# A change to a kernel

A Trainium2 kernel in raw Bass. Each change is traced through the code before it is run; then its result is given, and at the end why.

## The kernel

This version passes the check below. Parts that the changes do not touch are left out, as marked.

~~~python
from contextlib import ExitStack
import concourse.bass as bass
from concourse import mybir
ALU = mybir.AluOpType
ACT = mybir.ActivationFunctionType
F32 = mybir.dt.float32
F32R = mybir.dt.float32r
BF16 = mybir.dt.bfloat16
I32 = mybir.dt.int32
U32 = mybir.dt.uint32
AX_X = mybir.AxisListType.X
P = 128
EPS = 1e-5
NEG = -1e30
def bank_uses(short, pairs, banks):
    use, at = [], 0
    for is_short in short:
        for g in range(pairs):
            use.append(at)
            at += 1 if not is_short or g % 2 else 0
    last = {u: n for n, u in enumerate(use)}
    before = [last[u - banks] if u >= banks else last[at + u - banks] - len(use) for u in use]
    assert at % banks == 0
    return [u % banks for u in use], before
def attention_moe_kernel(nc, x, ctx, g_xattn, g_ffn, w_q, b_q, w_k, b_k, w_v, b_v, w_o, b_o,
                         gate_w, expert_w, out):
    B, T, D = x.shape
    E = gate_w.shape[0]
    HD = 16
    KD = D // P
    TT = T // P
    NT = B * TT
    PAIRS = P // (2 * HD)
    KB = 64
    NKB = T // KB
    TILES = KD * NKB * PAIRS
    BLOCKS = KD * NKB
    BANKS = 4
    RING = 4
    LAG = 3
    SCALE = HD ** -0.5
    STACK_DMAS = 2 * 2 * 4
    assert SCALE == 0.25 and KD == 2 and NKB == 8 and TT == 4 and E == 8 and B >= 3
    ROW = D + 4
    ID, MEAN, VAR, RSTD = D, D + 1, D + 2, D + 3
    SHIFT = MEAN
    REGION = B * T + P
    SLOTS = 8
    STEPS = -(-(NT + E) // SLOTS)
    GC = P // TT
    ROUTE_STEPS = 6
    ROUTED = STEPS * SLOTS
    KEY_BLOCKS = 0, 7, 1, 6, 2, 5, 3, 4
    SHORT = [T - KB * kb <= T // 2 for _ in range(KD) for kb in KEY_BLOCKS]
    BANK_OF, READ_BEFORE = bank_uses(SHORT, PAIRS, BANKS)
    AT_CTX = 0, 1
    AT_PROJ = (7, 9), (12, 15), (33, 36), (43, 46)
    AT_XHAT = 28, 24
    AT_V = (49, 52), (57, 60)
    AT_Y = (17, 19), (20, 23)
    AT_X1T = 29, 31
    AT_GATE, AT_LOGITS, AT_RANK = 37, 43, 51
    AT_ATTN = 43, 11
    AT_X_STATS = 8, 13, 15, 19
    AT_X_VAR = 22, 25
    AT_X1_STATS = 25, 26, 27, 29
    AT_X1_VAR = 31, 32
    LO_LATER = 3
    AT_IDENTITY = 8, 10
    AT_EXPERT = 22, 28, 33, 38, 44, 50, 55, 60
    EXPERT_BANK = 1, 0, 0, 0, 0, 1, 1, 1
    PROJ_BANK = 0, 1, 0, 0
    PROJ = ("k", 0), ("k", 1), ("q", 0), ("q", 1)
    def queries(kb):
        return T - KB * kb
    def natural(v):
        return v.rearrange("p (kb i) -> p kb i", i=KB)
    def split_order(v, j):
        if PROJ[j][0] == "k":
            return v.rearrange("p (i kb) -> p kb i", kb=NKB)
        return natural(v)
    with ExitStack() as es:
        def score_columns(n, width):
            half = T // 2 * (n % 2) if SHORT[n // PAIRS] else 0
            return scores_ps[:, BANK_OF[n], half:half + width]
        def sb(name, shape, dt=F32):
            return es.enter_context(nc.sbuf_tensor(name, shape, dt))
        def sem(name):
            return es.enter_context(nc.semaphore(name))
# ... lines 90 to 98 left out
        v_scaled = sb("v_scaled", [P, RING, PAIRS, 2 * HD])
        probs = sb("probs", [P, RING, PAIRS, T])
        neg_max = sb("neg_max", [P, RING, PAIRS])
        z_sum = sb("z_sum", [P, RING, PAIRS])
# ... lines 103 to 126 left out
        gateT = sb("gateT", [P, KD, GC])
        expert_rows = split[:].rearrange("p j h t -> p (j h t)").bitcast(F32).rearrange(
            "p (e d) -> p e d", d=D)
        expertT = sb("expertT", [P, KD, E, D])
        first_wins = sb("first_wins", [P, TT, E])
        x1_rows = sb("x1_rows", [P, TT, ROW])
        x1T = sb("x1T", [P, KD, T])
        gated_identity = xhat[:, 0:KD, :]
        gate_mean = sb("gate_mean", [E, 1])
        best = sb("best", [P, TT])
        ranked = sb("ranked", [P, TT, E])
        top_rank = sb("top_rank", [P, TT])
        onehot = sb("onehot", [P, TT, E], BF16)
        batch_seen = sb("batch_seen", [P, E], BF16)
        seen = sb("seen", [P, E], BF16)
        place = sb("place", [P, TT, E])
        dest_f = sb("dest_f", [P, TT])
        dest = sb("dest", [P, TT], U32)
        ids = sb("ids", [P, NT], U32)
        region_base = sb("region_base", [P, TT, E])
        earlier_bf = sb("earlier_bf", [P, P], BF16)
        ones_bf = sb("ones_bf", [P, P], BF16)
        padding = sb("padding", [P, ROW])
        thresholds = sb("thresholds", [1, E, NT])
        upto = sb("upto", [1, E, E])
        tile_no = sb("tile_no", [1, ROUTED, E])
        past = sb("past", [1, E, NT])
        tiles_of = sb("tiles_of", [1, E])
        tiles_upto = sb("tiles_upto", [1, E, E])
        ends = sb("ends", [1, E])
        logitsT = sb("logitsT", [P, P])
        ended = x1T[0:1, 0, 0:ROUTED * E].rearrange("p (r e) -> p r e", e=E)
        ended_tiles = x1T[0:1, 1, 0:ROUTED * E].rearrange("p (r e) -> p r e", e=E)
        expert_f = sb("expert_f", [1, ROUTED])
        first_tile = sb("first_tile", [1, ROUTED])
        in_region = sb("in_region", [1, ROUTED])
        row_f = sb("row_f", [1, ROUTED])
        tile_expert = sb("tile_expert", [1, ROUTED], I32)
        tile_row = sb("tile_row", [1, ROUTED], I32)
        pad_row = sb("pad_row", [1, E], I32)
        rows_in = sb("rows_in", [P, SLOTS, ROW])
        v_flat = v_rows[:].rearrange("p a k g d -> p (a k g d)")
        h_rows = v_flat[:, 0:SLOTS * D].rearrange("p (s d) -> p s d", d=D)
        hT = v_flat[:, SLOTS * D:(SLOTS + 4) * D].rearrange("p (s k t) -> p s k t", s=4, k=KD)
        scores_ps = es.enter_context(nc.psum_tensor("scores_ps", [P, BANKS, T], F32))
        attn_ps = es.enter_context(nc.psum_tensor("attn_ps", [P, KD, T], F32))
        misc_ps = es.enter_context(nc.psum_tensor("misc_ps", [P, 2, T], F32))
        split_dram = nc.dram_tensor("split_dram", [B, 4, 2, P, T], F32, kind="Internal").ap()
        regions = nc.dram_tensor("regions", [E * REGION + P, ROW], F32, kind="Internal").ap()
        wk_loaded = sem("wk_loaded")
        wq_loaded = sem("wq_loaded")
        wv_loaded = sem("wv_loaded")
        wo_loaded = sem("wo_loaded")
        gates_loaded = sem("gates_loaded")
        experts_in = sem("experts_in")
        x_loaded = sem("x_loaded")
        ctx_loaded = sem("ctx_loaded")
        consts_zeroed = sem("consts_zeroed")
        consts_ready = sem("consts_ready")
        kstack_zeroed = sem("kstack_zeroed")
        v_zeroed = sem("v_zeroed")
        gateT_zeroed = sem("gateT_zeroed")
        gates_ready = sem("gates_ready")
        wq_scaled = sem("wq_scaled")
        wo_scaled = sem("wo_scaled")
        ln_stats = sem("ln_stats")
        ln_mean_var = sem("ln_mean_var")
        ln_var_eps = sem("ln_var_eps")
        ln_rstd = sem("ln_rstd")
        x_centred = sem("x_centred")
        xhat_ready = sem("xhat_ready")
        resid_ready = sem("resid_ready")
        ctxT_filled = [sem(f"ctxT_filled{k}") for k in range(KD)]
        ctxT_copied = [sem(f"ctxT_copied{k}") for k in range(KD)]
        xhatT_filled = [sem(f"xhatT_filled{k}") for k in range(KD)]
        xhatT_copied = [sem(f"xhatT_copied{k}") for k in range(KD)]
        proj_filled = [sem(f"proj_filled_{a}{m}") for a, m in PROJ]
        proj_hi = [sem(f"proj_hi_{a}{m}") for a, m in PROJ]
        proj_lo = [sem(f"proj_lo_{a}{m}") for a, m in PROJ]
        split_stored = [sem(f"split_stored_{a}{m}") for a, m in PROJ]
        stack_loaded = [sem(f"stack_loaded{h}") for h in range(KD)]
        v_filled = [sem(f"v_filled{i}") for i in range(2)]
        v_copied = [sem(f"v_copied{i}") for i in range(2)]
        scores_done = sem("scores_done")
# ... lines 211 to 221 left out
        gateT_filled = sem("gateT_filled")
        gateT_copied = sem("gateT_copied")
        gate_step = sem("gate_step")
        gated_identity_zeroed = sem("gated_identity_zeroed")
        gated_identity_ready = sem("gated_identity_ready")
        shift_ready = sem("shift_ready")
        gate_centred = sem("gate_centred")
        x1T_filled = [sem(f"x1T_filled{k}") for k in range(KD)]
        x1T_copied = [sem(f"x1T_copied{k}") for k in range(KD)]
        x1_stats = sem("x1_stats")
        x1_mean_var = sem("x1_mean_var")
        x1_var_eps = sem("x1_var_eps")
        x1_rstd = sem("x1_rstd")
        logitsT_filled = sem("logitsT_filled")
        logitsT_copied = sem("logitsT_copied")
        logits_filled = sem("logits_filled")
        logits_read = sem("logits_read")
        route = sem("route")
        onehot_ready = sem("onehot_ready")
        rank_filled = sem("rank_filled")
        rank_read = sem("rank_read")
        seen_ready = sem("seen_ready")
        dest_ready = sem("dest_ready")
        regions_stored = sem("regions_stored")
        padding_ready = sem("padding_ready")
        padding_stored = sem("padding_stored")
        counts_filled = sem("counts_filled")
        plan = sem("plan")
        plan_ready = sem("plan_ready")
        tile_loaded = [sem(f"tile_loaded{s}") for s in range(SLOTS)]
        h_ready = sem("h_ready")
        hT_filled = sem("hT_filled")
        hT_copied = sem("hT_copied")
        expert_filled = sem("expert_filled")
        expert_read = [sem(f"expert_read{s}") for s in range(SLOTS)]
        row_stored = [sem(f"row_stored{s}") for s in range(SLOTS)]
        x_t = x.rearrange("b (t p) d -> b p t d", p=P)
        ctx_t = ctx.rearrange("b (t p) d -> b p t d", p=P)
        out_rows = out.rearrange("b t d -> (b t) d")
        y_banks = attn_ps[:, 1], misc_ps[:, 0]
        hT_banks = [scores_ps[:, i, 0:D] for i in range(4)]
        expert_banks = [attn_ps[:, 0, 0:D], attn_ps[:, 1, 0:D], misc_ps[:, 0, 0:D], misc_ps[:, 1, 0:D]]
        block = es.enter_context(nc.Block())
        @block.sync
        def _(sp):
            def on_all(v):
                return v.rearrange("(a n) -> a n", a=1).partition_broadcast(P)
            def load_x(c):
                sp.dma_start(x_ring[:, bass.ds(TT * (c % 4), TT), :],
                             x_t[bass.ds(c, 1)].rearrange("a p t d -> (a p) t d")).then_inc(x_loaded, 16)
            def load_ctx(c):
                sp.dma_start(ctx_in[:], ctx_t[bass.ds(c, 1)].rearrange("a p t d -> (a p) t d"))\
                    .then_inc(ctx_loaded, 16)
            def store_split(c, j):
                sp.wait_ge(proj_lo[j], c + 1)
                sp.wait_ge(proj_hi[j], c + 1)
                sp.dma_start(split_dram[bass.ds(c, 1), j].rearrange("a h p t -> (a p) h t"),
                             split[:, j].bitcast(F32)).then_inc(split_stored[j], 16)
            def load_stack(c, h, a, free=None, count=0):
                stack = (kstack, qstack)[a][h]
                sp.wait_ge(split_stored[2 * a + h], 16 * (c + 1))
                if free is not None:
                    sp.wait_ge(free, count)
                for head in range(2):
                    for prod in range(4):
                        part = prod % 2 if a == 0 else prod // 2
                        src = split_dram[bass.ds(c, 1), 2 * a + h, part].rearrange(
                            "a (g s d) t -> s (a d) g t", s=2, d=HD)[head]
                        row = 64 * head + HD * prod
                        dst = stack[row:row + HD, :, head, :] if a == 0 else stack[row:row + HD, :, :]
                        sp.dma_start(dst.bitcast(F32), src).then_inc(stack_loaded[h], 16)
            def load_bias(dst, v, done):
                for k in range(KD):
                    sp.dma_start(dst[:, k:k + 1], v.rearrange("(k p a) -> k p a", p=P, a=1)[k])\
                        .then_inc(done, 16)
            def load_weights(dst, w, done):
                sp.dma_start(dst[:], w.rearrange("(k p) n -> p k n", p=P)).then_inc(done, 16)
            load_ctx(0)
            load_bias(bk, b_k, wk_loaded)
            load_weights(wk, w_k, wk_loaded)
            load_x(0)
            load_bias(bq, b_q, wq_loaded)
# ... lines 304 to 356 left out
            def load_tile(i, s, first):
                at = sp.value_load(tile_row[0:1, bass.ds(SLOTS * i + s, 1)], min_val=0,
                                   max_val=E * REGION)
                if not first:
                    sp.wait_ge(row_stored[s], 16 * i)
                sp.dma_start(rows_in[:, s, :], regions[bass.ds(at, P), :]).then_inc(tile_loaded[s], 16)
            for s in range(SLOTS):
                load_tile(0, s, first=True)
            with sp.Fori(1, STEPS) as i:
                for s in range(SLOTS):
                    load_tile(i, s, first=False)
            for s in range(SLOTS):
                sp.wait_ge(row_stored[s], 16 * STEPS)
        @block.gpsimd
        def _(pool):
# ... lines 372 to 408 left out
            def rstd_of(c):
                pool.wait_ge(ln_var_eps, c + 1)
                nc.gpsimd.tensor_tensor(rstd[:], var_eps[:], minus_half[:], ALU.pow).then_inc(ln_rstd, 1)
            def x_row(c, t):
                return x_ring[:, bass.ds(TT * (c % 4) + t, 1), :].rearrange("p a d -> p (a d)")
            def centre(c, ts):
                if 0 in ts:
                    for k in range(KD):
                        pool.wait_ge(xhatT_filled[k], c)
                for t in ts:
                    last = nc.gpsimd.tensor_tensor(xhat[:, t, :], x_row(c, t),
                                                   mean_var[:, t, 0:1].to_broadcast([P, D]), ALU.subtract)
                if TT - 1 in ts:
                    last.then_inc(x_centred, 1)
            def normalise_x(c, ts):
                if 0 in ts:
                    pool.wait_ge(x_centred, c)
                    pool.wait_ge(ln_rstd, c + 1)
                for t in ts:
                    last = nc.gpsimd.tensor_tensor(xhat[:, t, :], xhat[:, t, :],
                                                   rstd[:, t:t + 1].to_broadcast([P, D]), ALU.mult)
                if TT - 1 in ts:
                    last.then_inc(xhat_ready, 1)
            def residual(c, ts):
                if 0 in ts:
                    pool.wait_ge(xhat_ready, c + 1)
                for t in ts:
                    last = nc.gpsimd.tensor_tensor(x_row(c, t), x_row(c, t), bo_all[:], ALU.add)
                if TT - 1 in ts:
                    last.then_inc(resid_ready, 1)
            def x1_rstd_of(c):
                pool.wait_ge(x1_var_eps, c + 1)
                nc.gpsimd.tensor_tensor(x1_rows[:, :, RSTD], x1_eps[:], minus_half[:], ALU.pow)\
                    .then_inc(x1_rstd, 1)
            def scatter(c, t):
                if t == 0:
                    pool.wait_ge(padding_ready, 1)
                    pool.wait_ge(dest_ready, c + 1)
                    pool.wait_ge(x1_rstd, c + 1)
                    pool.wait_ge(shift_ready, c + 1)
                nc.gpsimd.indirect_dma_start(
                    regions[:, :], bass.IndirectOffsetOnAxis(ap=dest[:, t:t + 1], axis=0),
                    x1_rows[:, t, :], None).then_inc(regions_stored, 16)
# ... lines 452 to 505 left out
            def store_tile(count, s):
                pool.wait_ge(padding_ready, 1)
                pool.wait_ge(expert_read[s], count)
                nc.gpsimd.indirect_dma_start(
                    out_rows, bass.IndirectOffsetOnAxis(ap=rows_in[:, s, ID:ID + 1].bitcast(U32), axis=0),
                    rows_in[:, s, 0:D], None, bounds_check=last_id, oob_is_err=False)\
                    .then_inc(row_stored[s], 16)
            last_id = nc.gpsimd.to_reg(B * T - 1)
            with pool.Fori(1, STEPS + 1) as count:
                for s in range(SLOTS):
                    store_tile(count, s)
        @block.tensor
        def _(pe):
            def transposes(bank, source, k):
                for t in range(TT):
                    last = nc.tensor.transpose(bank[:, P * t:P * (t + 1)],
                                               source[:, t, P * k:P * (k + 1)], identity[:])
                return last
            def transpose_ctx(c, k):
                if k == 0:
                    pe.wait_ge(ctx_loaded, 16 * (c + 1))
                    if not (isinstance(c, int) and c < 2):
                        pe.wait_ge(seen_ready, c - 1)
                    elif c == 1:
                        pe.wait_ge(proj_lo[3], c)
                transposes(misc_ps[:, k], ctx_in, k).then_inc(ctxT_filled[k], 1)
            def transpose_xhat(c, k):
                pe.wait_ge(xhat_ready, c + 1)
                if k == 1 or isinstance(c, int) and c < 2:
                    pe.wait_ge(proj_lo[k], c + 1)
                else:
                    pe.wait_ge(y_added[1], c - 1)
                transposes(misc_ps[:, k], xhat, k).then_inc(xhatT_filled[k], 1)
            def project(c, j, k):
                a, m = PROJ[j]
                src, w = (ctxT, wk) if a == "k" else (xhatT, wq)
                if k == 0:
                    for i in range(KD):
                        pe.wait_ge(ctxT_copied[i] if a == "k" else xhatT_copied[i], c + 1)
                    if j == 3:
                        pe.wait_ge(proj_lo[2], c + 1)
                half = nc.tensor.matmul(misc_ps[:, PROJ_BANK[j], :], w[:, k, P * m:P * (m + 1)], src[:, k, :],
                                        start=(k == 0), stop=(k == KD - 1))
                if k == KD - 1:
                    half.then_inc(proj_filled[j], 1)
            def project_v(c, i, t):
                if t == 0:
                    if i == 1:
                        pe.wait_ge(v_copied[0], c + 1)
                    elif not (isinstance(c, int) and c == 0):
                        pe.wait_ge(attn_copied[0], c)
                cols = slice(P * (2 * i + t), P * (2 * i + t + 1))
                for k in range(KD):
                    last = nc.tensor.matmul(attn_ps[:, 0, D * t:D * (t + 1)], ctxT[:, k, cols],
                                            wv[:, k, :], start=(k == 0), stop=(k == KD - 1))
                if t == 1:
                    last.then_inc(v_filled[i], 1)
            def project_out(c, i, t, bank_free=None, count=0):
# ... lines 564 to 570 left out
                for h in range(KD):
                    last = nc.tensor.matmul(y_banks[i][:, D * t:D * (t + 1)], attnT[:, h, cols],
                                            wo[:, h, :], start=(h == 0), stop=(h == KD - 1))
                if t == 1:
                    last.then_inc(y_filled[i], 1)
            def keys_of(h, g, kb):
                return kstack[h][:, g].rearrange("p s (i kb) -> p (s i) kb", kb=NKB)[:, :, kb]
            def transpose_x1(c, k, bank_free=None, count=0):
                for i in range(2):
                    pe.wait_ge(y_added[i], c + 1)
                if k == 1 and bank_free is not None:
                    pe.wait_ge(bank_free, count)
                transposes((attn_ps[:, 1], misc_ps[:, 1])[k], x1_rows, k).then_inc(x1T_filled[k], 1)
            def gate(c):
                for k in range(KD):
                    pe.wait_ge(x1T_copied[k], c + 1)
                for k in range(KD):
                    for t in range(TT):
                        last = nc.tensor.matmul(attn_ps[GC * t:GC * (t + 1), 1, 0:P], gateT[:, k, :],
                                                x1T[:, k, P * t:P * (t + 1)],
                                                start=(k == 0), stop=(k == KD - 1))
                last.then_inc(logitsT_filled, 1)
            def logits(c):
                pe.wait_ge(logitsT_copied, c + 1)
                last = nc.tensor.transpose(misc_ps[:, 1, 0:P], logitsT[:], identity[:])
                last.then_inc(logits_filled, 1)
            def ranks(c, bank_free, count):
                pe.wait_ge(bank_free, count)
                pe.wait_ge(onehot_ready, c + 1)
                pe.wait_ge(seen_ready, c + 1)
                out_all = misc_ps[:, 0, 0:TT * E]
                nc.tensor.matmul(out_all, earlier_bf[:], onehot[:].rearrange("p t e -> p (t e)"),
                                 start=True, stop=False)
                nc.tensor.matmul(out_all.rearrange("p (t e) -> p t e", t=TT), ones_bf[:],
                                 seen[:].unsqueeze(1).to_broadcast([P, TT, E]), start=False, stop=False)
                for t in range(TT - 1):
                    after = TT - 1 - t
                    last = nc.tensor.matmul(
                        misc_ps[:, 0, E * (t + 1):E * TT].rearrange("p (t e) -> p t e", t=after),
                        ones_bf[:], onehot[:, t:t + 1, :].to_broadcast([P, after, E]),
                        start=False, stop=(t == TT - 2))
                last.then_inc(rank_filled, 1)
            def transpose_expert(e):
                for k in range(KD):
                    for f in range(KD):
                        last = nc.tensor.transpose(
                            misc_ps[:, EXPERT_BANK[e], D * k + P * f:D * k + P * (f + 1)],
                            expert_rows[:, KD * e + f, P * k:P * (k + 1)], identity[:])
                last.then_inc(expertT_filled, 1)
            def score(b, n, first):
                blk, g = divmod(n, PAIRS)
                h, kb = blk // NKB, KEY_BLOCKS[blk % NKB]
                L = queries(kb)
                if kb == 0 and g == 0:
                    pe.wait_ge(stack_loaded[h], 16 * STACK_DMAS * (b + 1))
                for m in (n, n + 1):
                    if not (first and READ_BEFORE[m] < 0):
                        pe.wait_ge(exp_done, TILES * b + READ_BEFORE[m] + 1)
                    product = nc.tensor.matmul(score_columns(m, L), keys_of(h, m % PAIRS, kb),
                                               qstack[h][:, m % PAIRS, KB * kb:T],
                                               start=not (SHORT[blk] and m == n + 1), stop=False)
                if m % (NKB * PAIRS) == NKB * PAIRS - 1:
                    product.then_inc(half_scored[h], 1)
                if SHORT[blk]:
                    both = scores_ps[:, BANK_OF[n], :].rearrange("p (a q) -> p a q", a=2)[:, :, 0:KB]
                    nc.tensor.matmul(both, identity_bf[:],
                                     causal_bf[:].unsqueeze(1).to_broadcast([P, 2, KB]),
                                     start=False, stop=True).then_inc(scores_done, 2)
                else:
                    for m in (n, n + 1):
                        nc.tensor.matmul(score_columns(m, KB), identity_bf[:], causal_bf[:],
                                         start=False, stop=True).then_inc(scores_done, 1)
            def times_v(b, blk, first=False):
# ... lines 644 to 653 left out
                for g in range(PAIRS):
                    last = nc.tensor.matmul(attn_ps[32 * g:32 * (g + 1), h, KB * kb:T],
                                            v_scaled[:, slot, g, :], probs[:, slot, g, 0:queries(kb)],
                                            start=(kb == 0), stop=(kb == KEY_BLOCKS[-1]))
                last.then_inc(pv_done, 1)
# ... lines 659 to 723 left out
            for k in range(KD):
                project(0, 1, k)
            transpose_xhat(0, 0)
            transpose_xhat(0, 1)
            pe.wait_ge(wq_scaled, 2)
            for j in (2, 3):
                for k in range(KD):
                    project(0, j, k)
            pe.wait_ge(gate_centred, 1)
            for k in range(KD):
                last = nc.tensor.transpose(attn_ps[:, 0, E * k:E * (k + 1)],
                                           gate_rows[:, P * k:P * (k + 1)], identity[0:E, 0:E])
            last.then_inc(gateT_filled, 1)
            pe.wait_ge(wv_loaded, 48)
            pe.wait_ge(gateT_copied, 1)
            for i in range(2):
                for t in range(2):
                    project_v(0, i, t)
            pe.wait_ge(kstack_zeroed, 2)
            pe.wait_ge(consts_ready, 2)
            iteration(0, first=True)
            with pe.Fori(1, B - 1) as b:
                iteration(b)
            iteration(B - 1, prep=False)
            for blk in range(-LAG, 0):
                times_v(B, blk)
            for i in range(2):
                for t in range(2):
                    project_out(B - 1, i, t, seen_ready, B)
            transpose_x1(B - 1, 0)
            transpose_x1(B - 1, 1, expertT_copied, E)
            gate(B - 1)
            logits(B - 1)
            ranks(B - 1, y_added[1], B)
            pe.wait_ge(seen_ready, B + 1)
            nc.tensor.matmul(attn_ps[:, 0, 0:E], ones_bf[:], seen[:], start=True, stop=True)\
                .then_inc(counts_filled, 1)
            def transpose_h(i, s):
                pe.wait_ge(h_ready, SLOTS * i + s + 1)
                for k in range(KD):
                    last = nc.tensor.transpose(hT_banks[s % 4][:, P * k:P * (k + 1)],
                                               h_rows[:, s, P * k:P * (k + 1)], identity[:])
                last.then_inc(hT_filled, 1)
            def times_expert(i, s, first):
                e = pe.value_load(tile_expert[0:1, bass.ds(SLOTS * i + s, 1)], min_val=0, max_val=E - 1)
                pe.wait_ge(hT_copied, SLOTS * i + s + 1)
                if s >= 4:
                    pe.wait_ge(expert_read[s - 4], i + 1)
                elif not first:
                    pe.wait_ge(expert_read[s + 4], i)
                for k in range(KD):
                    last = nc.tensor.matmul(expert_banks[s % 4], hT[:, s % 4, k, :],
                                            expertT[:, k, bass.ds(e, 1), :].rearrange("p a f -> p (a f)"),
                                            start=(k == 0), stop=(k == KD - 1))
                last.then_inc(expert_filled, 1)
            pe.wait_ge(plan_ready, 2)
            transpose_h(0, 0)
            transpose_h(0, 1)
            def step(i, first=False, last=False):
                for s in range(SLOTS):
                    if s + 2 < SLOTS:
                        transpose_h(i, s + 2)
                    elif not last:
                        transpose_h(i + 1, s + 2 - SLOTS)
                    times_expert(i, s, first)
            step(0, first=True)
            with pe.Fori(1, STEPS - 1) as i:
                step(i)
            step(STEPS - 1, last=True)
        @block.scalar
        def _(act):
            def copy(dst, src, filled, count, copied):
                act.wait_ge(filled, count)
                nc.scalar.copy(dst, src).then_inc(copied, 1)
            def split_hi(c, j):
                a, m = PROJ[j]
                act.wait_ge(proj_filled[j], c + 1)
                if not (isinstance(c, int) and c == 0):
                    act.wait_ge(split_stored[j], 16 * c)
                nc.scalar.activation(split_order(split[:, j, 0, :], j), natural(misc_ps[:, PROJ_BANK[j], :]),
                                     ACT.Identity,
                                     bias=(bk if a == "k" else bq)[:, m:m + 1]).then_inc(proj_hi[j], 1)
            def copy_attn(b, h):
                act.wait_ge(pv_done, BLOCKS * b + NKB * (h + 1))
                nc.scalar.copy(attnT[:, h, :], attn_ps[:, h, :]).then_inc(attn_copied[h], 1)
            def exps(b, n, first):
                blk, g = divmod(n, PAIRS)
                slot = blk % RING
                act.wait_ge(max_done, TILES * b + n + 1)
                if g == 0 and not (first and blk < RING):
                    act.wait_ge(pv_done, BLOCKS * b + blk - RING + 1)
                L = queries(KEY_BLOCKS[blk % NKB])
                nc.scalar.activation(probs[:, slot, g, 0:L], score_columns(n, L), ACT.Exp,
                                     bias=neg_max[:, slot, g:g + 1],
                                     accum_out=z_sum[:, slot, g:g + 1]).then_inc(exp_done, 1)
            def prepare(c, n):
                if n == AT_CTX[0]:
                    if not (isinstance(c, int) and c == 0):
                        act.wait_ge(v_filled[1], c)
                    copy(ctxT[:, 0, :], misc_ps[:, 0, :], ctxT_filled[0], c + 1, ctxT_copied[0])
                if n == AT_XHAT[0]:
                    if not (isinstance(c, int) and c == 0):
                        act.wait_ge(proj_filled[3], c)
                    copy(xhatT[:, 0, :], misc_ps[:, 0, :], xhatT_filled[0], c + 1, xhatT_copied[0])
                for j in range(4):
                    if n == AT_PROJ[j][1]:
                        split_hi(c, j)
            def copy_x1T(c, k):
                copy(x1T[:, k, :], (attn_ps[:, 1, :], misc_ps[:, 1, :])[k], x1T_filled[k], c + 1,
                     x1T_copied[k])
            def copy_logits(c):
                copy(logitsT[:], attn_ps[:, 1, 0:P], logitsT_filled, c + 1, logitsT_copied)
            def iteration(b, first=False, last=False):
                for n in range(TILES):
# ... lines 838 to 841 left out
                    if n in AT_X1T and not first:
                        copy_x1T(b - 1, AT_X1T.index(n))
                    if n == AT_GATE and not first:
                        copy_logits(b - 1)
                    if n == AT_ATTN[0]:
                        copy_attn(b, 0)
                    exps(b, n, first)
            prepare(0, AT_CTX[0])
            act.wait_ge(wk_loaded, 48)
            prepare(0, AT_PROJ[0][1])
            act.wait_ge(wq_loaded, 48)
            nc.scalar.mul(wq[:], wq[:], SCALE).then_inc(wq_scaled, 1)
            nc.scalar.mul(bq[:], bq[:], SCALE).then_inc(wq_scaled, 1)
            act.wait_ge(wq_scaled, 2)
            for n in (AT_XHAT[0], AT_PROJ[1][1], AT_PROJ[2][1], AT_PROJ[3][1]):
                prepare(0, n)
            act.wait_ge(gates_loaded, 32)
            nc.scalar.activation(gates[:], gates_in[:], ACT.Tanh).then_inc(gates_ready, 1)
            act.wait_ge(gateT_filled, 1)
            nc.scalar.copy(gateT[:, :, 0:E], attn_ps[:, 0, 0:KD * E].rearrange("p (k e) -> p k e", k=KD))\
                .then_inc(gateT_copied, 1)
            iteration(0, first=True)
            with act.Fori(1, B - 1) as b:
                iteration(b)
            iteration(B - 1, last=True)
            copy_attn(B - 1, 1)
            for k in range(KD):
                copy_x1T(B - 1, k)
            copy_logits(B - 1)
            act.wait_ge(plan_ready, 1)
            for e in range(E // 2, E):
                at = act.value_load(pad_row[0:1, e:e + 1], min_val=e * REGION, max_val=e * REGION + B * T)
                act.dma_start(regions[bass.ds(at, P), :], padding[:]).then_inc(padding_stored, 16)
            def normalise(i, s):
                act.wait_ge(tile_loaded[s], 16 * (i + 1))
                nc.scalar.activation(h_rows[:, s, :], rows_in[:, s, 0:D], ACT.Identity,
                                     bias=rows_in[:, s, SHIFT:SHIFT + 1],
                                     scale=rows_in[:, s, RSTD:RSTD + 1]).then_inc(h_ready, 1)
            def step(i, last=False):
                for s in range(SLOTS):
                    copy(hT[:, s % 4].rearrange("p k t -> p (k t)"), hT_banks[s % 4], hT_filled,
                         SLOTS * i + s + 1, hT_copied)
                    if s + 4 < SLOTS:
                        normalise(i, s + 4)
                    elif not last:
                        normalise(i + 1, s + 4 - SLOTS)
            for s in range(4):
                normalise(0, s)
            with act.Fori(0, STEPS - 1) as i:
                step(i)
            step(STEPS - 1, last=True)
        @block.vector
        def _(dve):
            def zero_stack(h):
                nc.vector.memset(kstack[h][0:64, :, 1, :].bitcast(F32), 0.0)
                nc.vector.memset(kstack[h][64:128, :, 0, :].bitcast(F32), 0.0).then_inc(kstack_zeroed, 1)
            def centre_gate():
                dve.wait_ge(experts_in, 16)
                nc.vector.memset(gateT[:, :, E:], 0.0).then_inc(gateT_zeroed, 1)
                nc.vector.reduce_sum(gate_mean[:], gate_rows[:], AX_X).then_inc(gate_step, 1)
                dve.wait_ge(gate_step, 1)
                nc.vector.tensor_scalar(gate_mean[:], gate_mean[:], 1.0 / D, None, ALU.mult)\
                    .then_inc(gate_step, 1)
                dve.wait_ge(gate_step, 2)
                nc.vector.tensor_scalar(gate_rows[:], gate_rows[:], gate_mean[:], None, ALU.subtract)\
                    .then_inc(gate_centred, 1)
            def scale_wo():
                dve.wait_ge(gates_ready, 1)
                dve.wait_ge(wo_loaded, 32)
                nc.vector.tensor_scalar(wo[:], wo[:], gates[:, 0:1], None, ALU.mult)
                nc.vector.tensor_scalar(bo_all[:], bo_all[:], gates[:, 0:1], None, ALU.mult)\
                    .then_inc(wo_scaled, 1)
            def split_lo(c, j):
                a, m = PROJ[j]
                dve.wait_ge(proj_hi[j], c + 1)
                nc.vector.scalar_tensor_tensor(
                    split_order(split[:, j, 1, :], j), natural(misc_ps[:, PROJ_BANK[j], :]),
                    (bk if a == "k" else bq)[:, m:m + 1],
                    split_order(split[:, j, 0, :], j).bitcast(F32), ALU.add, ALU.subtract).then_inc(proj_lo[j], 1)
            def copy_v(c, i, s):
                if s == 0:
                    dve.wait_ge(v_filled[i], c + 1)
                for head in range(2):
                    dst = v_rows[64 * head:64 * (head + 1), bass.ds(c % 2, 1),
                                 4 * i + s:4 * i + s + 3:2, :, HD * head:HD * (head + 1)]
                    src = attn_ps[64 * s:64 * (s + 1), 0, :].rearrange(
                        "p (t g s d) -> p s t g d", t=2, s=2, d=HD)[:, head]
                    bias = bv_all[64 * s:64 * (s + 1)].rearrange(
# ... lines 930 to 934 left out
            def add_y(b, i):
                dve.wait_ge(y_filled[i], b + 1)
                if i == 0:
                    dve.wait_ge(resid_ready, b + 1)
                    dve.wait_ge(regions_stored, 16 * TT * b + 16)
                nc.vector.tensor_tensor(x1_rows[:, 2 * i:2 * i + 2, 0:D],
                                        y_banks[i].rearrange("p (t d) -> p t d", t=2),
                                        x_ring[:, bass.ds(TT * (b % 4) + 2 * i, 2), :], ALU.add)\
                    .then_inc(y_added[i], 1)
            def after(c, k):
                dve.wait_ge(route, ROUTE_STEPS * c + k)
            def finish(c, n):
# ... lines 947 to 949 left out
                if n in AT_X1_STATS:
# ... lines 951 to 957 left out
                    if t == TT - 1:
                        last.then_inc(x1_stats, 1)
                logits = misc_ps[:, 1, 0:P].rearrange("p (t e) -> p t e", t=TT)[:, :, 0:E]
                rank = misc_ps[:, 0, 0:TT * E].rearrange("p (t e) -> p t e", t=TT)
                def over_experts(v):
                    return v.unsqueeze(2).to_broadcast([P, TT, E])
# ... lines 964 to 1013 left out
            def maxes(b, n, first):
                blk, g = divmod(n, PAIRS)
                L = queries(KEY_BLOCKS[blk % NKB])
                if not SHORT[blk]:
                    dve.wait_ge(scores_done, TILES * b + n + 1)
                    nc.vector.tensor_reduce(neg_max[:, blk % RING, g:g + 1], score_columns(n, L),
                                            AX_X, ALU.max, negate=True).then_inc(max_done, 1)
                elif n % 2 == 0:
                    dve.wait_ge(scores_done, TILES * b + n + 2)
                    both = scores_ps[:, BANK_OF[n], :].rearrange("p (a q) -> p a q", a=2)[:, :, 0:L]
                    nc.vector.tensor_reduce(neg_max[:, blk % RING, g:g + 2], both,
                                            AX_X, ALU.max, negate=True).then_inc(max_done, 2)
            def invert_z(b, blk):
                if blk < 0:
                    b, blk = b - 1, blk + BLOCKS
                dve.wait_ge(exp_done, TILES * b + PAIRS * (blk + 1))
                nc.vector.reciprocal(z_inv[:, blk % RING, :], z_sum[:, blk % RING, :])\
                    .then_inc(zinv_done, 1)
# ... lines 1032 to 1052 left out
            def normalise_first():
                dve.wait_ge(ln_rstd, 1)
                for t in range(TT):
                    last = nc.vector.tensor_scalar(xhat[:, t, :], x_ring[:, t, :], mean_var[:, t, 0:1],
                                                   rstd[:, t:t + 1], ALU.subtract, ALU.mult)
                last.then_inc(xhat_ready, 1)
            def prepare(c, n):
                if n == AT_CTX[1]:
                    if not (isinstance(c, int) and c == 0):
                        dve.wait_ge(v_filled[1], c)
                    dve.wait_ge(ctxT_filled[1], c + 1)
                    nc.vector.tensor_copy(ctxT[:, 1, :], misc_ps[:, 1, :]).then_inc(ctxT_copied[1], 1)
                if n == AT_XHAT[1]:
                    dve.wait_ge(xhatT_filled[1], c + 1)
                    if not (isinstance(c, int) and c == 0):
                        dve.wait_ge(proj_filled[3], c)
                    nc.vector.tensor_copy(xhatT[:, 1, :], misc_ps[:, 1, :]).then_inc(xhatT_copied[1], 1)
                for j in range(4):
                    if n == AT_PROJ[j][1] + LO_LATER:
# ... lines 1072 to 1076 left out
            def gate_identity(n):
                if n == AT_IDENTITY[0]:
                    for k in range(KD):
                        dve.wait_ge(xhatT_filled[k], B)
                    nc.vector.memset(gated_identity, 0.0).then_inc(gated_identity_zeroed, 1)
                if n == AT_IDENTITY[1]:
                    dve.wait_ge(gated_identity_zeroed, 1)
                    for k in range(KD):
                        last = nc.vector.tensor_scalar(gated_identity[:, k, P * k:P * (k + 1)],
                                                       identity[:], gates[:, 1:2], None, ALU.mult)
                    last.then_inc(gated_identity_ready, 1)
            def copy_expert(e):
                dve.wait_ge(expertT_filled, e + 1)
                if e == 0:
                    dve.wait_ge(gated_identity_ready, 1)
                nc.vector.scalar_tensor_tensor(
                    expertT[:, :, e, :], misc_ps[:, EXPERT_BANK[e], :].rearrange("p (k f) -> p k f", k=KD),
                    gates[:, 1:2], gated_identity, ALU.mult, ALU.add).then_inc(expertT_copied, 1)
            def iteration(b, first=False, ln=True, prep=True):
# ... lines 1096 to 1132 left out
            iteration(0, first=True)
            with dve.Fori(1, B - 2) as b:
                iteration(b)
            iteration(B - 2, ln=False)
            iteration(B - 1, ln=False, prep=False)
            invert_z(B, -2)
            invert_z(B, -1)
            for n in range(TILES):
                finish(B - 1, n)
            steps = [0]
            def then(instruction):
                steps[0] += 1
                instruction.then_inc(plan, 1)
                dve.wait_ge(plan, steps[0])
            def over_tiles(v):
                return v.unsqueeze(1).to_broadcast([1, ROUTED, E])
            dve.wait_ge(counts_filled, 1)
            counts = attn_ps[0:1, 0, 0:E]
            nc.vector.tensor_tensor(pad_row[:], counts, region_base[0:1, 0, :], ALU.add)\
                .then_inc(plan_ready, 1)
            then(nc.vector.tensor_tensor(past[:], counts.unsqueeze(2).to_broadcast([1, E, NT]),
                                         thresholds[:], ALU.is_gt))
            then(nc.vector.reduce_sum(tiles_of[:], past[:], AX_X))
            then(nc.vector.tensor_tensor(tiles_upto[:], tiles_of[:].unsqueeze(1).to_broadcast([1, E, E]),
                                         upto[:], ALU.mult))
            then(nc.vector.reduce_sum(ends[:], tiles_upto[:], AX_X))
            then(nc.vector.tensor_tensor(ended, tile_no[:], over_tiles(ends[:]), ALU.is_ge))
            nc.vector.tensor_tensor(ended_tiles, ended, over_tiles(tiles_of[:]), ALU.mult)
            then(nc.vector.reduce_sum(expert_f[:], ended, AX_X))
            then(nc.vector.reduce_sum(first_tile[:], ended_tiles, AX_X))
            then(nc.vector.tensor_tensor(in_region[:], tile_no[:, :, 0], first_tile[:], ALU.subtract))
            then(nc.vector.scalar_tensor_tensor(in_region[:], expert_f[:], float(E), in_region[:],
                                                ALU.is_lt, ALU.mult))
            then(nc.vector.scalar_tensor_tensor(row_f[:], expert_f[:], float(REGION // P), in_region[:],
                                                ALU.mult, ALU.add))
            nc.vector.tensor_scalar(tile_expert[:], expert_f[:], float(E - 1), None, ALU.min)
            nc.vector.tensor_scalar(tile_row[:], row_f[:], float(P), None, ALU.mult)\
                .then_inc(plan_ready, 1)
            def add_rows(i, s):
                dve.wait_ge(expert_filled, SLOTS * i + s + 1)
                nc.vector.tensor_tensor(rows_in[:, s, 0:D], rows_in[:, s, 0:D], expert_banks[s % 4],
                                        ALU.add).then_inc(expert_read[s], 1)
            with dve.Fori(0, STEPS) as i:
                for s in range(SLOTS):
                    add_rows(i, s)
_INS = ["x", "ctx_1024", "g_xattn", "g_ffn", "L0_xattn_w_q", "L0_xattn_b_q", "L0_xattn_w_k",
        "L0_xattn_b_k", "L0_xattn_w_v", "L0_xattn_b_v", "L0_xattn_w_o", "L0_xattn_b_o",
        "L0_ffn_gate_w", "L0_ffn_expert_w"]
def kernel(**inputs):
    import numpy as _np
    import concourse.bacc as _bacc
    from concourse import mybir as _mybir
    from concourse.bass_utils import run_bass_kernel_spmd as _run
    nc = _bacc.Bacc("TRN2", target_bir_lowering=False, num_devices=1)
    arrays, args = {}, []
    for name in _INS:
        a = _np.ascontiguousarray(inputs[name])
        arrays[f"in_{name}"] = a
        args.append(nc.dram_tensor(f"in_{name}", a.shape, _mybir.dt.from_np(a.dtype),
                                   kind="ExternalInput").ap())
    shape = tuple(inputs["x"].shape)
    args.append(nc.dram_tensor("out_x", shape, _mybir.dt.float32, kind="ExternalOutput").ap())
    attention_moe_kernel(nc, *args)
    r = _run(nc, [arrays], core_ids=[0])
    return r.results[0]["out_x"]
~~~

## The check

Each version is built for the chip and then run in the instruction-level simulator with its race detector on. The run must end, and the outputs must be finite and agree with the reference within bounds. A version can fail by a data race, a semaphore race, a deadlock, NaN or inf, wrong values, a read of memory that it has not written, or a refusal by the build. The simulator fills memory that was never written with NaN and refuses most reads of bytes that still belong to an earlier tile.

## Change 1, to the kernel above

~~~diff
--- before.py
+++ after.py
@@ -45,7 +45,8 @@
     ID, MEAN, VAR, RSTD = D, D + 1, D + 2, D + 3
     SHIFT = MEAN
     REGION = B * T + P
-    SLOTS = 8
+    DEPTH = 5
+    SLOTS = 2 * DEPTH
     STEPS = -(-(NT + E) // SLOTS)
     GC = P // TT
     ROUTE_STEPS = 6
@@ -164,10 +165,11 @@
         tile_expert = sb("tile_expert", [1, ROUTED], I32)
         tile_row = sb("tile_row", [1, ROUTED], I32)
         pad_row = sb("pad_row", [1, E], I32)
-        rows_in = sb("rows_in", [P, SLOTS, ROW])
+        rows_in = probs[:].rearrange("p r g t -> p (r g t)")[:, 0:SLOTS * ROW].rearrange(
+            "p (s r) -> p s r", r=ROW)
         v_flat = v_rows[:].rearrange("p a k g d -> p (a k g d)")
         h_rows = v_flat[:, 0:SLOTS * D].rearrange("p (s d) -> p s d", d=D)
-        hT = v_flat[:, SLOTS * D:(SLOTS + 4) * D].rearrange("p (s k t) -> p s k t", s=4, k=KD)
+        hT = v_flat[:, SLOTS * D:(SLOTS + DEPTH) * D].rearrange("p (s k t) -> p s k t", s=DEPTH, k=KD)
         scores_ps = es.enter_context(nc.psum_tensor("scores_ps", [P, BANKS, T], F32))
         attn_ps = es.enter_context(nc.psum_tensor("attn_ps", [P, KD, T], F32))
         misc_ps = es.enter_context(nc.psum_tensor("misc_ps", [P, 2, T], F32))
@@ -259,8 +261,8 @@
         ctx_t = ctx.rearrange("b (t p) d -> b p t d", p=P)
         out_rows = out.rearrange("b t d -> (b t) d")
         y_banks = attn_ps[:, 1], misc_ps[:, 0]
-        hT_banks = [scores_ps[:, i, 0:D] for i in range(4)]
-        expert_banks = [attn_ps[:, 0, 0:D], attn_ps[:, 1, 0:D], misc_ps[:, 0, 0:D], misc_ps[:, 1, 0:D]]
+        hT_banks = [scores_ps[:, i, 0:D] for i in range(4)] + [misc_ps[:, 0, 0:D]]
+        expert_banks = [attn_ps[:, i, 0:D] for i in range(2)]
         block = es.enter_context(nc.Block())
         @block.sync
         def _(sp):
@@ -761,18 +763,18 @@
             def transpose_h(i, s):
                 pe.wait_ge(h_ready, SLOTS * i + s + 1)
                 for k in range(KD):
-                    last = nc.tensor.transpose(hT_banks[s % 4][:, P * k:P * (k + 1)],
+                    last = nc.tensor.transpose(hT_banks[s % DEPTH][:, P * k:P * (k + 1)],
                                                h_rows[:, s, P * k:P * (k + 1)], identity[:])
                 last.then_inc(hT_filled, 1)
             def times_expert(i, s, first):
                 e = pe.value_load(tile_expert[0:1, bass.ds(SLOTS * i + s, 1)], min_val=0, max_val=E - 1)
                 pe.wait_ge(hT_copied, SLOTS * i + s + 1)
-                if s >= 4:
-                    pe.wait_ge(expert_read[s - 4], i + 1)
+                if s >= 2:
+                    pe.wait_ge(expert_read[s - 2], i + 1)
                 elif not first:
-                    pe.wait_ge(expert_read[s + 4], i)
+                    pe.wait_ge(expert_read[s - 2 + SLOTS], i)
                 for k in range(KD):
-                    last = nc.tensor.matmul(expert_banks[s % 4], hT[:, s % 4, k, :],
+                    last = nc.tensor.matmul(expert_banks[s % 2], hT[:, s % DEPTH, k, :],
                                             expertT[:, k, bass.ds(e, 1), :].rearrange("p a f -> p (a f)"),
                                             start=(k == 0), stop=(k == KD - 1))
                 last.then_inc(expert_filled, 1)
@@ -879,7 +881,7 @@
                                      scale=rows_in[:, s, RSTD:RSTD + 1]).then_inc(h_ready, 1)
             def step(i, last=False):
                 for s in range(SLOTS):
-                    copy(hT[:, s % 4].rearrange("p k t -> p (k t)"), hT_banks[s % 4], hT_filled,
+                    copy(hT[:, s % DEPTH].rearrange("p k t -> p (k t)"), hT_banks[s % DEPTH], hT_filled,
                          SLOTS * i + s + 1, hT_copied)
                     if s + 4 < SLOTS:
                         normalise(i, s + 4)
@@ -1170,7 +1172,7 @@
                 .then_inc(plan_ready, 1)
             def add_rows(i, s):
                 dve.wait_ge(expert_filled, SLOTS * i + s + 1)
-                nc.vector.tensor_tensor(rows_in[:, s, 0:D], rows_in[:, s, 0:D], expert_banks[s % 4],
+                nc.vector.tensor_tensor(rows_in[:, s, 0:D], rows_in[:, s, 0:D], expert_banks[s % 2],
                                         ALU.add).then_inc(expert_read[s], 1)
             with dve.Fori(0, STEPS) as i:
                 for s in range(SLOTS):
~~~

### Trace

1. The diff, hunk by hunk.
 - `DEPTH = 5`, `SLOTS = 10`: bears on STEPS, ROUTED, the plan tensors and three semaphore lists.
 - `rows_in` stops being its own tensor and becomes a view of `probs`.
 - `hT` gets 5 slots and starts at column `10*D` of `v_flat`.
 - `hT_banks` gains `misc_ps` bank 0; `expert_banks` shrinks to the two `attn_ps` banks.
 - PE: `transpose_h` uses `s % DEPTH`. `times_expert` uses `s % 2`, `hT` slot `s % DEPTH`, and waits at distance 2.
 - ACT: `copy` uses `s % DEPTH`. DVE: `add_rows` reads `expert_banks[s % 2]`.

2. Sizes. D = 256 (`KD == 2`), T = 512 (`NKB == 8`, KB 64), PAIRS = 4, ROW = 260. `probs` is `[P, 4, 4, 512]` = 8192 fp32 columns, and the view takes 10*260 = 2600. For `v_flat`, `copy_v` reads `"p (t g s d)"` with t=2, s=2, d=16 over 512 columns, so g = 8. With `bass.ds(c % 2, 1)`, key blocks up to index 7 and d = 32, `v_rows` holds 2*8*8*32 = 4096 columns. The new use is (10+5)*256 = 3840, so it fits. One `hT` slot is k*t = 2*128 = 256 columns, so 5*256 splits correctly. SBUF use falls, since `rows_in` (8320 bytes per partition) goes and the one-row plan tensors grow at most a little.

3. Does ROUTED still fit `ended`, a 512-column slice of x1T? It needs ROUTED*8 <= 512, so ROUTED <= 64. B is not printed. The old code needed ceil((4B+8)/8)*8 <= 64, so B <= 14. With the new rounding, B=8 gives 40 (4 steps of 10), B=12 gives 60, B=13 gives 60, and only B=14 gives 70. A batch of 3 gives STEPS 2 and an empty `Fori(1, 1)` on PE. The printed lines do not settle B; only that one permitted size would overflow. The initialisation of `tile_no` is left out, though its declared shape follows ROUTED.

4. Who last touches `probs` before `rows_in` is loaded? ACT writes it in `exps`; PE reads it in `times_v`. After the last `times_v(B, blk)`, PE issues the rest and finally the matmul with `counts_filled`. The Trainium skill's TensorE page states that matmuls start and complete in program order, so `counts_filled` covers those reads. DVE waits on `counts_filled`, writes `tile_row`, and raises `plan_ready` to 2. `load_tile` first does `sp.value_load(tile_row...)` and uses that value as the DMA address. The SP wait before it is left out; the first load depends on `tile_row` in any case. The ACT writes precede the PE reads through the scaling and PV chain. No printed reader of `probs` follows.

5. Is the view written before being read? DMA writes all 260 columns of slot s, `tile_loaded[s]` reaches 16, and `normalise` waits `16 * (i + 1)`. Pool reads `ID` as U32 out of the same slot after `expert_read[s]`. `bitcast` on a same-size fp32 view is a form used elsewhere on APs, such as `dst.bitcast(F32)`. Slot reuse is held by `row_stored[s] >= 16*i`, one semaphore per slot, with one DMA in flight on it.

6. hT banks. `transpose_h(s)` waits only for h_ready s+1. Could it overwrite a bank not yet copied? ACT order is normalise 0..3, then copy 0, normalise 4, copy 1, normalise 5, and so on. Slot 5 reuses bank 0: h_ready 6 follows copy 1, hence copy 0, on ACT's strict FIFO queue. Slot 4 uses the new bank and needs h_ready 5. Across steps, slot (1,0) has sequence 10 and bank 0; its previous user was sequence 5. normalise(1,0) is issued after copy(0,6). Closed, with one more slot of slack than at depth 4. Since 10 % 5 = 0, the residues continue across the step boundary.

7. The new bank, `misc_ps[:, 0]`. Earlier users are the ctx and xhat transposes, projections, y, the expert transposes and ranks. `finish(B - 1, n)` reads the ranks on DVE before the plan. `copy_expert` is also DVE work, and `ranks` waits `y_added[1]` before its final write. PE waits `plan_ready` 2 before the first transpose. Afterwards only PE writes it and ACT copies it, and `expert_banks` no longer includes it. No two roles share a bank.

8. hT slots in SBUF. copy(s) overwrites the slot read by times_expert(s-5). It waits hT_filled s+1. PE issues transpose(s) just before times_expert(s-2), after times_expert(s-3), so the older matmuls have completed. Sequence 5 confirms it: transpose 5 is issued before times_expert 3 and after times_expert 2, whereas the slot's reader is times_expert 0.

9. h_rows reuse. At s=6, normalise(i+1,0) follows copy(i,6), which waited hT_filled 10i+7, so transpose(i,0) finished reading. At s=9, slot 3 follows hT_filled 10i+10. Slots 0..9 end at column 2560, exactly where hT starts.

10. Expert banks. s=0 and s=1 in the first step have no wait. s=2 waits `expert_read[0] >= 1`; s=9 waits `expert_read[7]`. In step i, s=0 waits `expert_read[8] >= i` and s=1 waits `expert_read[9] >= i`. These match bank s % 2 as 8 and 9 are the preceding users. DVE reads bank s % 2 after its own `expert_filled` count, and PE rewrites that bank only after the `expert_read` wait, so PE and DVE never share a bank at once. The first writes to `attn_ps` banks follow the DVE reads of `counts` and ACT's `copy_logits`, through `plan_ready` and `logitsT_copied`.

11. Is there a cycle? times_expert(s) needs add_rows(s-2), which needs only expert_filled s-1, already issued by PE. transpose(s+2) needs normalise(s+2), issued on ACT after copy(s-2). That copy needs transpose(s-2), issued long before. normalise(i+1,0) needs the reload of slot 0: store after add_rows(i,0), itself after times_expert(i,0). At copy(i,6), PE has issued times_expert up to (i,3), so slot 0 progresses without waiting for ACT's later work. On the last step no transpose 10 or 11 is issued, and normalise stops too. Counts match: h_ready, hT_filled and expert_filled each rise 10 per step.

12. Limits. Six semaphores are added to a list of about 130, below the 256 on the core, of which some are reserved. PSUM is unchanged. The value loads grow from 8 to 10 per body; each value is used in its own slot only.

13. Nothing printed breaks. The riskiest new access is the `rows_in` DMA into `probs`, closed by the in-order PE chain into `counts_filled` and then `plan_ready`. The remaining doubt is the unprinted batch size (14 only) and the SP lines left out. A pass is expected.

Verdict before the run: it passes the check (chance of passing: 88 in 100).

### Result

The version passed the check.

## Why change 1 passed

A near version failed with a data race:

~~~text
PsumBankConflict: PSUM bank conflict (core 0): DVE READ(attn_ps) and the earlier PE WRITE(attn_ps) both use PSUM bank 4, partitions 0-31, and nothing orders them: the earlier instruction is PE instruction #1953 and engine DVE is only synchronized with PE instructions through #1947.
Prior Instruction I-2783 :  PE Matmult out=[dt.float32@attn_ps_set+384:[[1024, 128], [1, 128]]] in=[dt.float32@identity_set:[[128, 128], [1, 128]], dt.float32@v_rows_set+1152:[[4096, 128], [1, 128]]] start_tensor_calc=True stop_tensor_calc=True is_transpose=True tile_size=(128, 128) tile_position=(0, 0)  update:S[hT_filled]++1
[cut]
~~~

From that version to this one:

~~~diff
--- before.py
+++ after.py
@@ -262,6 +262,6 @@
         out_rows = out.rearrange("b t d -> (b t) d")
         y_banks = attn_ps[:, 1], misc_ps[:, 0]
-        hT_banks = [scores_ps[:, i, 0:D] for i in range(4)] + [attn_ps[:, 0, D:]]
-        expert_banks = [v[:, i, 0:D] for v in (attn_ps, misc_ps) for i in range(2)] + [attn_ps[:, 1, D:]]
+        hT_banks = [scores_ps[:, i, 0:D] for i in range(4)] + [misc_ps[:, 0, 0:D]]
+        expert_banks = [attn_ps[:, i, 0:D] for i in range(2)]
         block = es.enter_context(nc.Block())
         @block.sync
@@ -770,10 +770,10 @@
                 e = pe.value_load(tile_expert[0:1, bass.ds(SLOTS * i + s, 1)], min_val=0, max_val=E - 1)
                 pe.wait_ge(hT_copied, SLOTS * i + s + 1)
-                if s >= DEPTH:
-                    pe.wait_ge(expert_read[s - DEPTH], i + 1)
+                if s >= 2:
+                    pe.wait_ge(expert_read[s - 2], i + 1)
                 elif not first:
-                    pe.wait_ge(expert_read[s + DEPTH], i)
+                    pe.wait_ge(expert_read[s - 2 + SLOTS], i)
                 for k in range(KD):
-                    last = nc.tensor.matmul(expert_banks[s % DEPTH], hT[:, s % DEPTH, k, :],
+                    last = nc.tensor.matmul(expert_banks[s % 2], hT[:, s % DEPTH, k, :],
                                             expertT[:, k, bass.ds(e, 1), :].rearrange("p a f -> p (a f)"),
                                             start=(k == 0), stop=(k == KD - 1))
@@ -1173,5 +1173,5 @@
             def add_rows(i, s):
                 dve.wait_ge(expert_filled, SLOTS * i + s + 1)
-                nc.vector.tensor_tensor(rows_in[:, s, 0:D], rows_in[:, s, 0:D], expert_banks[s % DEPTH],
+                nc.vector.tensor_tensor(rows_in[:, s, 0:D], rows_in[:, s, 0:D], expert_banks[s % 2],
                                         ALU.add).then_inc(expert_read[s], 1)
             with dve.Fori(0, STEPS) as i:
~~~

The easiest place to break was PSUM: five `hT_banks` slots and the expert outputs must share eight banks, and the bank, not the column range, is what conflicts. The PSUM page of the Trainium skill gives that rule: guard by bank × quadrant, not by address.

The near version put the fifth transpose slot at `attn_ps[:, 0, D:]`, in the same bank as the expert output `attn_ps[:, 0, 0:D]`. Its message names the pair: a PE transpose that updates `hT_filled`, written to `attn_ps_set+384` (the second 128 columns of that upper half), and a DVE read of `attn_ps` in bank 4. The DVE read is most likely `add_rows` on `expert_banks[0]`. That read waits only for its own `expert_filled` count, reached at PE #1947 at the latest, while PE had gone on to the transpose at #1953.

In the passing version the fifth slot is `misc_ps[:, 0, 0:D]`, and `expert_banks` keeps only `attn_ps` banks 0 and 1. Transposes and expert products therefore share no bank. With two expert banks, `pe.wait_ge(expert_read[s - 2], i + 1)`, or `expert_read[s - 2 + SLOTS]` at `i`, holds each expert write after the first two until DVE has read that bank. The near version's `expert_read[s - DEPTH]` did not order the transpose after the read.

On a chip. No chip run of this version is shown, and a pass in the simulator leaves that open.

The trace in hindsight. The forecast was right. Steps 7 and 10 decided it: no two roles share a bank in the new loop, and the distance-2 wait guards each expert bank.



The pass settles step 3's batch doubt for the tested shape, and step 4's left-out SP wait as far as the race detector sees.

To carry over. When a ring of PSUM slots is deepened, list the bank of every slot of each role. A free half of the columns of a bank that another engine reads is not a free slot unless the write and that read are ordered.
